# A change to a kernel

A Trainium2 kernel in raw Bass. Each change is traced through the code before it is run; then its result is given, and at the end why.

## The inputs

The reference program's inputs, by name, type and shape:

~~~text
x: float32 [1, 256, 512]
ctx_2048: float32 [1, 4096, 512]
L0_xattn_wq: float32 [512, 512]
L0_xattn_bq: float32 [512]
L0_xattn_wkv: float32 [1024, 512]
L0_xattn_bkv: float32 [1024]
L0_xattn_wp: float32 [512, 512]
L0_xattn_bp: float32 [512]
L0_attn_weight_qkv: float32 [3072, 512]
L0_attn_weight_proj: float32 [512, 2048]
L0_ffn_w_gate_up: float32 [4096, 512]
L0_ffn_w_down: float32 [512, 2048]
~~~

## The kernel

This version passes the check below. Parts that the changes do not touch are left out, as marked.

~~~python
from contextlib import ExitStack
import numpy as np
import concourse.bass as bass
from concourse import mybir
F32 = mybir.dt.float32
F32R = mybir.dt.float32r
BF16 = mybir.dt.bfloat16
ALU = mybir.AluOpType
ACT = mybir.ActivationFunctionType
AX = mybir.AxisListType
P = 128
N = 256
NT = N // P
# ... lines 14 to 27 left out
XSCALE = float(DH) ** -0.5
NKV = 4
QPG = 4
# ... lines 31 to 36 stand in the diff
EPS = 1e-5
CTX0 = 2
NCTX = M // D
# ... lines 40 to 42 left out
FF0 = SQ0 + 2 * NKV
FF_UNITS = 4
NSTREAM = FF0 + 3 * FF_UNITS
class Order:
    def __init__(self, eng, sem):
        self.eng, self.sem, self.base, self.n, self.start = eng, sem, 0, 0, 0
    def step(self, instruction):
        instruction.then_inc(self.sem, 1)
        self.n += 1
        self.eng.wait_ge(self.sem, self.base + self.n)
    def enter(self, done_before, i, steps):
        self.base, self.n, self.steps = done_before + i * steps, 0, steps
    def leave(self, done_before, iterations):
        assert self.n == self.steps, (self.n, self.steps)
        self.base, self.n = done_before + iterations * self.steps, 0
def positive(value):
    return not isinstance(value, int) or value > 0
def wait(eng, sem, value):
    if positive(value):
        eng.wait_ge(sem, value)
def perceiver(nc, x_in, stream, wq_in, wp_in, bias_cols, bias_rows, out):
    with ExitStack() as ctx:
        def sem(name):
            return ctx.enter_context(nc.semaphore(name))
        def sb(name, shape, dt, scope=None):
            return (scope or ctx).enter_context(nc.sbuf_tensor(name, shape, dt))
# ... lines 69 to 82 left out
        ident = sb("ident", [P, P], F32)
# ... lines 84 to 93 left out
        tok_inv = sb("tok_inv", [P, NT], F32)
        m_part = sb("m_part", [P, CHUNKS, NT], F32)
        neg_m = sb("neg_m", [P, NT], F32)
# ... lines 97 to 103 stand in the diff
        with ExitStack() as ab:
            v_all = sb("v_all", [P, H, MT, DH], F32, ab)
            with ExitStack() as prep:
# ... lines 107 to 137 left out
        with ExitStack() as cd:
            f_ring.append(sb("f_ring2", [P, KT, D], F32, cd))
            h_ring.append(sb("h_ring2", [P, KT, D], F32R, cd))
            l_ring.append(sb("l_ring2", [P, KT, D], F32R, cd))
            xt_h = sb("xt_h", [P, KT, N], F32R, cd)
            xt_l = sb("xt_l", [P, KT, N], F32R, cd)
# ... lines 144 to 150 stand in the diff
                vs_l = sb("vs_l", [P, NT, NKV * HD], F32R, c)
                vg_h = sb("vg_h", [P, NT, HD], F32R, c)
# ... lines 153 to 161 stand in the diff
                gate = sb("gate", [P, 2, D], F32, d)
                hid = sb("hid", [P, 2, D], F32, d)
                ht_h = sb("ht_h", [P, KT, N], F32R, d)
                ht_l = sb("ht_l", [P, KT, N], F32R, d)
        ps = ctx.enter_context(nc.psum_tensor("ps", [P, 8, 512], F32))
        def bank(i):
            return ps[:, i, :]
# ... lines 169 to 177 left out
        piece_h, piece_l, wv_loaded = sem("piece_h"), sem("piece_l"), sem("wv_loaded")
        x_loaded, rows_loaded, w_loaded = sem("x_loaded"), sem("rows_loaded"), [sem("w_loaded0"), sem("w_loaded1")]
        biases_loaded = sem("biases_loaded")
# ... lines 181 to 187 stand in the diff
        q_done, qh_ready, ql_ready = sem("q_done"), sem("qh_ready"), sem("ql_ready")
        q_stored = sem("q_stored")
        v_done, v_evac = sem("v_done"), sem("v_evac")
# ... lines 191 to 202 left out
        ot_evac, merge_done, o_done = sem("ot_evac"), sem("merge_done"), sem("o_done")
        proj_done = sem("proj_done")
# ... lines 205 to 211 stand in the diff
        pp_done = sem("pp_done")
        gu_done, gate_ready, hid_ready = sem("gu_done"), sem("gate_ready"), sem("hid_ready")
# ... lines 214 to 222 left out
        def high(act, s, which, loads):
            act.wait_ge(f_loaded[which], 16 * loads)
            nc.scalar.copy(h_ring[which][:], f_ring[which][:]).then_inc(h_ready, 1)
        def low(dve, s, which):
# ... lines 227 to 232 stand in the diff
        def wait_piece(eng, kt, piece, chunk, n):
            if kt < KT - 1:
# ... lines 235 to 237 left out
        def three_pass(out_ap, lh, ll, rh, rl, start, stop):
            nc.tensor.matmul(out_ap, lh, rh, start=start, stop=False)
            nc.tensor.matmul(out_ap, lh, rl, start=False, stop=False)
            return nc.tensor.matmul(out_ap, ll, rh, start=False, stop=stop)
        def row_statistics(order, t):
            order.step(nc.vector.bn_stats(stats[:, t, :], x_cur[:, t, :]))
            order.step(nc.vector.bn_aggr(mean_var[:, t, :], stats[:, t, :]))
            nc.vector.tensor_scalar_add(var_eps[:, t:t + 1], mean_var[:, t, 1:2], EPS).then_inc(var_ready, 1)
        def normalize_rows(dve, nth):
            for t in range(NT):
                dve.wait_ge(rstd_ready, NT * nth + t + 1)
                nc.vector.tensor_scalar(x_hat[:, t, :], x_cur[:, t, :], mean_var[:, t, 0:1], rstd[:, t:t + 1],
                                        ALU.subtract, ALU.mult).then_inc(xhat_ready, 1)
        def quantize(order, values, biggest, scale, inverse, tiles):
            order.step(nc.vector.tensor_reduce(biggest, values, axis=AX.X, op=ALU.max,
                                               apply_absolute_value=True))
            scales(order, biggest, scale, inverse)
            for t in range(tiles):
                order.step(nc.vector.tensor_scalar(values[:, t, :], values[:, t, :], inverse[:, t:t + 1],
                                                   MAGIC, ALU.mult, ALU.add))
            order.step(nc.vector.tensor_scalar(values, values, MAGIC, QMAX, ALU.subtract, ALU.min))
        def scales(order, biggest, scale, inverse):
            order.step(nc.vector.tensor_scalar(scale, biggest, 1.0 / QMAX, QMIN_SCALE, ALU.mult, ALU.max))
            order.step(nc.vector.reciprocal(inverse, scale))
        def quantize_tokens(order, values, tok_q, heads_maxima=None):
            order.step(nc.vector.tensor_reduce(amax[:], values[:] if heads_maxima is None else heads_maxima[:],
                                               axis=AX.X, op=ALU.max, apply_absolute_value=True))
            scales(order, amax[:], tok_s[:], tok_inv[:])
            for t in range(NT):
                order.step(nc.vector.tensor_scalar(values[:, t, :], values[:, t, :], tok_inv[:, t:t + 1],
                                                   MAGIC, ALU.mult, ALU.add))
                order.step(nc.vector.tensor_scalar(values[:, t, :], values[:, t, :], MAGIC, QMAX,
                                                   ALU.subtract, ALU.min))
                nc.vector.tensor_scalar_max(tok_q[:, t, :], values[:, t, :], -QMAX).then_inc(quant_ready, 1)
        def transpose_tokens(t, tok_q):
            to = bank(4 + t).bitcast(BF16).rearrange("p (k n) -> p k n", n=P)
            for kt in range(KT):
                last = nc.tensor.transpose(to[:, kt, :], tok_q[:, t, kt * P:(kt + 1) * P], ident_b[:])
            return last
        def is_last(g):
            return isinstance(g, int) and g == NKV - 1
        def is_last_unit(u):
            return isinstance(u, int) and u == FF_UNITS - 1
        def needs_third(u):
            return not isinstance(u, int) or u + 2 < FF_UNITS
        @block.sync
        def _(sp):
# ... lines 285 to 301 left out
            def load_q(to, done, h):
                for r, src in enumerate((qh_dram, qh_dram, ql_dram)):
                    sp.dma_start(to[r * DH:(r + 1) * DH, :].bitcast(F32), src[bass.ts(h, DH), :]).then_inc(done, 16)
# ... lines 305 to 385 left out
            with sp.Fori(1, FF_UNITS) as u:
                for k, which in enumerate((2, 0, 1)):
# ... lines 388 to 394 left out
        def _(pool):
            order = Order(pool, pool_order)
# ... lines 397 to 401 left out
            order.step(nc.gpsimd.memset(minus_half[:], -0.5))
            for tile in (ident, ident_b, pick):
                order.step(nc.gpsimd.memset(tile[:], 0.0))
            nc.gpsimd.memset(ones[:], 1.0).then_inc(consts_ready, 1)
            for tile in (ident, ident_b):
                nc.gpsimd.affine_select(out=tile[:], in_=tile[:], compare_op=ALU.not_equal, fill=1.0, base=0,
                                        pattern=[[-1, P]], channel_multiplier=1).then_inc(consts_ready, 1)
            for first in range(0, P, DH):
                order.step(nc.gpsimd.affine_select(out=pick[:, 0:DH], in_=pick[:, 0:DH], compare_op=ALU.not_equal,
                                                   fill=1.0, base=-first, pattern=[[-1, DH]], channel_multiplier=1))
                order.step(nc.gpsimd.affine_select(out=pick[:, DH:DH + 1], in_=pick[:, DH:DH + 1],
                                                   compare_op=ALU.not_equal, fill=1.0, base=-first,
                                                   pattern=[[-1, 1]], channel_multiplier=1))
# ... lines 415 to 422 left out
            def sum_chunks(h, p):
                for n, c in enumerate(SUM_CHUNKS[1:]):
                    pool.wait_ge(exp_done, 8 * h + c + 1)
                    if n == 0:
                        wait(pool, sums_used, h - 1)
                    else:
                        pool.wait_ge(sums_done, NSUMS * h + n)
                    nc.gpsimd.tensor_tensor(p_sum[:, p, :], p_ring[:, 0, :] if n == 0 else p_sum[:, p, :],
                                            p_ring[:, c % 4, :], ALU.add).then_inc(sums_done, 1)
# ... lines 432 to 436 left out
                sum_chunks(2 * i, 0)
                sum_chunks(2 * i + 1, 1)
# ... lines 439 to 445 stand in the diff
                wait(pool, av_done, 4 * g)
                nc.gpsimd.tensor_copy(vg_h[:], vs_h[:, :, bass.ts(g, HD)].bitcast(F32)).then_inc(vg_ready, 1)
                nc.gpsimd.tensor_copy(vg_l[:], vs_l[:, :, bass.ts(g, HD)].bitcast(F32)).then_inc(vg_ready, 1)
            def low_part(s, w):
                pool.wait_ge(h_ready, s + 1)
                nc.gpsimd.tensor_tensor(l_ring[w][:], f_ring[w][:], h_ring[w][:].bitcast(F32),
                                        ALU.subtract).then_inc(l_ready, 1)
            copy_group(0)
            with pool.Fori(0, NKV - 1) as g:
# ... lines 455 to 460 left out
        def _(act):
            for kt in range(KT):
                act.wait_ge(piece_loaded[kt], 32)
                for raw, h, _ in first_pieces(kt):
                    nc.scalar.copy(h, raw).then_inc(piece_h if kt < KT - 1 else h_ready, 1)
# ... lines 466 to 474 left out
            def evacuate_tokens(transposed_before, tok_t):
                for t in range(NT):
                    act.wait_ge(tr_done, transposed_before + t + 1)
                    nc.scalar.copy(tok_t[:, :, t * P:(t + 1) * P], bank(4 + t).bitcast(BF16).rearrange(
                        "p (k n) -> p k n", n=P)[:, 0:KT, :]).then_inc(tr_evac, 1)
            def evacuate_transposed(count, banks, to):
                act.wait_ge(tr_done, count)
                for i, b in enumerate(banks):
                    per = KT // len(banks)
                    nc.scalar.copy(to[:, per * i:per * (i + 1), :].rearrange("p k n -> p (k n)"),
                                   bank(b).bitcast(BF16)).then_inc(tr_evac, 1)
            def context_chunk(i, k):
                c = 2 * i + k
                first, second = (isinstance(i, int) and c == n for n in range(2))
                if not first:
                    act.wait_ge(v_done, 4 * c)
                    high(act, c + 3, 1 - k, i + 1)
                for g in range(KT):
                    act.wait_ge(k_done, 4 * c + g + 1)
                    wait(act, k_stored[g], 32 * c)
                    nc.scalar.activation(kh_buf[:, g, :], bank(g % 2), ACT.Identity,
                                         bias=biases[:, KT + g:KT + g + 1]).then_inc(kh_evac, 1)
                    if first and g == 1:
                        act.wait_ge(wv_loaded, 16)
                        nc.scalar.copy(wkv_h[1][:], wkv_raw[:, 1]).then_inc(h_ready, 1)
                if first:
# ... lines 501 to 504 left out
                for mt in range(4):
# ... lines 506 to 508 left out
                    nc.scalar.copy(v_all[:, :, 4 * c + mt, :],
                                   bank(2 + mt % 2).rearrange("p (h d) -> p h d", d=DH)).then_inc(v_evac, 1)
                if second:
                    act.wait_ge(row_done, 1)
                    nc.scalar.copy(swp_row[:], bank(5)).then_inc(row_evac, 1)
                    act.wait_ge(row_done, 2)
                    nc.scalar.copy(sx_row[:], bank(6)[:, 0:N]).then_inc(row_evac, 1)
# ... lines 516 to 520 left out
            def evacuate_output(h):
                act.wait_ge(sums_used, h + 1)
                nc.scalar.copy(o_t[:], bank(6)).then_inc(ot_evac, 1)
            def exponentials(h, first=False):
                for c in range(CHUNKS):
                    if c == 1 and not first:
                        evacuate_output(h - 1)
                    act.wait_ge(s_done, 8 * h + c + 1)
                    wait(act, pv_done, 8 * h + c - 3)
                    summed = SUMS_BEFORE[c]
                    if summed is not None:
                        wait(act, sums_done, NSUMS * h + summed)
                    nc.scalar.activation(p_ring[:, c % 4, :], ps[:, 2 * (c % 2):2 * (c % 2) + 2, :].rearrange(
                        "p b n -> p (b n)"), ACT.Exp, scale=XSCALE).then_inc(exp_done, 1)
            exponentials(0, first=True)
# ... lines 536 to 541 left out
            def normalized_high(nth):
                for u in range(2):
                    act.wait_ge(xt_done, 2 * nth + u + 1)
                    nc.scalar.copy(xt_h[:, 2 * u:2 * u + 2, :].rearrange("p k n -> p (k n)"),
                                   bank(6 + u)).then_inc(xth_ready, 1)
            def flat(ap):
                return ap.rearrange("p a n -> p (a n)")
            normalized_high(0)
            for u in range(2):
                act.wait_ge(lin_done, 1 + u)
                nc.scalar.copy(flat(kt_h[:, 2 * u:2 * u + 2, :]), bank(4 + u)).then_inc(linh_ready, 1)
            high(act, SQ0, 0, uses(SQ0))
            for t in range(NT):
# ... lines 555 to 575 stand in the diff
                def half_high(w, half):
                    if half == 0:
                        act.wait_ge(f_loaded[w], 16 * (g + SQ0 // 2 + w))
                    at = slice(half * KT // 2, (half + 1) * KT // 2)
                    ins = nc.scalar.copy(h_ring[w][:, at, :], f_ring[w][:, at, :])
                    if half == 1:
                        ins.then_inc(h_ready, 1)
# ... lines 583 to 589 stand in the diff
                exponential(2, g)
# ... lines 591 to 606 stand in the diff
                    half_high(1, 0)
                else:
                    high(act, FF0, 2, uses(FF0))
                transposed_high(3)
                output_high(2)
# ... lines 612 to 624 stand in the diff
            group(NKV - 1)
            act.wait_ge(pp_done, NT * NKV)
            high(act, FF0 + 2, 1, uses(FF0 + 2))
            normalized_high(1)
            def silu(u, v):
                act.wait_ge(gu_done, 4 * u + 2 * v + 1)
                wait(act, hid_ready, 2 * u + v - 1)
                nc.scalar.activation(gate[:, v, :], bank(v), ACT.Silu).then_inc(gate_ready, 1)
            def hidden_high(u, v):
                act.wait_ge(hid_ready, 2 * u + v + 1)
                if v == 0:
                    wait(act, down_done, NT * u)
                nc.scalar.copy(flat(ht_h[:, 2 * v:2 * v + 2, :]), hid[:, v, :]).then_inc(hth_ready, 1)
# ... lines 638 to 659 left out
        def _(dve):
            order = Order(dve, dve_order)
            for kt in range(KT):
                for n, (raw, h, l) in enumerate(first_pieces(kt)):
                    wait_piece(dve, kt, piece_h, h_ready, n + 1)
                    nc.vector.tensor_tensor(l, raw, h.bitcast(F32), ALU.subtract).then_inc(
# ... lines 666 to 674 left out
            def weight_and_token_rows():
                dve.wait_ge(consts_ready, 3)
                for o in range(KT):
                    nc.vector.tensor_scalar(diag[:, o, :], ident[:], wp_s[:, o:o + 1], None,
                                            ALU.mult).then_inc(diag_ready, 1)
                dve.wait_ge(row_done, 1)
                for t in range(NT):
                    nc.vector.tensor_scalar(diag[:, t, :], ident[:], tok_s[:, t:t + 1], None,
                                            ALU.mult).then_inc(diag_ready, 1)
            def split_queries():
                dve.wait_ge(row_evac, 2)
                for g in range(KT):
                    dve.wait_ge(q_done, g // 2 + 1)
                    at = slice((g % 2) * N, (g % 2 + 1) * N)
                    order.step(nc.vector.scalar_tensor_tensor(
                        out=q_f, in0=bank(7 if g < 2 else 4)[:, at], scalar=wq_s[:, g:g + 1], in1=sx_row[:],
                        op0=ALU.mult, op1=ALU.mult))
                    nc.vector.tensor_scalar(qh_buf[:, g, :].bitcast(F32R), q_f, biases[:, g:g + 1], None,
                                            ALU.add).then_inc(qh_ready, 1)
                    dve.wait_ge(qh_ready, g + 1)
                    nc.vector.scalar_tensor_tensor(out=ql_buf[:, g, :].bitcast(F32R), in0=q_f, scalar=biases[:, g:g + 1],
                                                   in1=qh_buf[:, g, :], op0=ALU.add,
                                                   op1=ALU.subtract).then_inc(ql_ready, 1)
                    dve.wait_ge(ql_ready, g + 1)
            def k_low(c, g):
                dve.wait_ge(kh_evac, 4 * c + g + 1)
                nc.vector.scalar_tensor_tensor(out=kl_buf[:, g, :], in0=bank(g % 2),
                                               scalar=biases[:, KT + g:KT + g + 1],
                                               in1=kh_buf[:, g, :].bitcast(F32), op0=ALU.add,
                                               op1=ALU.subtract).then_inc(kl_evac, 1)
# ... lines 705 to 707 left out
            nc.vector.tensor_tensor(wkv_l[1][:], wkv_raw[:, 1], wkv_h[1][:].bitcast(F32),
                                    ALU.subtract).then_inc(l_ready, 1)
# ... lines 710 to 732 left out
            def chunk_maxima(h, first, last, mc0=0):
                for j in range(first, last):
                    dve.wait_ge(max_done, 16 * h + 2 * mc0 + j + 1)
                    nc.vector.reduce_max(m_part[:, mc0 + j // NT, j % NT:j % NT + 1], bank(4 + j % 2),
                                         AX.X).then_inc(max_read, 1)
# ... lines 738 to 750 left out
            def negate_maximum(h):
# ... lines 752 to 754 left out
                order.step(nc.vector.tensor_reduce(neg_hl[:, :, 0].bitcast(F32R),
                                                   m_part[:].rearrange("p c t -> p t c"), axis=AX.X, op=ALU.max,
                                                   negate=True))
                for t in range(NT):
                    nc.vector.tensor_scalar(neg_hl[:, t, 1:2], neg_m[:, t:t + 1], neg_hl[:, t, 0:1], None,
                                            ALU.subtract).then_inc(negm_ready, 1)
# ... lines 761 to 764 left out
            def normalize_output(h):
                dve.wait_ge(merge_done, h + 1)
                order.step(nc.vector.reciprocal(r_den[:], bank(7).rearrange("p (t c) -> p t c", c=64)[:, 0:NT, DH]))
                for t in range(NT):
                    nc.vector.scalar_tensor_tensor(out=o_all[:, t, bass.ts(h, DH)], in0=bank(7)[:, 64 * t:64 * t + DH],
                                                   scalar=r_den[:, t:t + 1], in1=bv_row[:, bass.ts(h, DH)],
                                                   op0=ALU.mult, op1=ALU.add).then_inc(o_done, 1)
            def output_maximum(h):
                dve.wait_ge(o_done, NT * h + NT)
                order.step(nc.vector.tensor_reduce(a_part[:, :, h], o_all[:, :, bass.ts(h, DH)], axis=AX.X,
# ... lines 775 to 779 left out
            def head(h, p, next_ones=4):
                first = isinstance(h, int) and h == 0
                if next_ones is not None:
                    chunk_maxima(h + 1, 4, 12)
                if not first:
# ... lines 785 to 788 left out
                if not first:
# ... lines 790 to 794 left out
            with dve.Fori(0, H // 2 - 2) as i:
                order.enter(4, i, 8)
                head(2 * i + 1, 1)
                head(2 * i + 2, 0)
                order.leave(4, H // 2 - 2)
# ... lines 800 to 806 left out
            for t in range(NT):
                dve.wait_ge(proj_done, t + 1)
                order.step(nc.vector.scalar_tensor_tensor(out=x_hat[:, t, :], in0=bank(t), scalar=tok_s[:, t:t + 1],
                                                          in1=swp_row[:], op0=ALU.mult, op1=ALU.mult))
                order.step(nc.vector.tensor_tensor(x_cur[:, t, :], x_cur[:, t, :], x_hat[:, t, :], ALU.add))
                row_statistics(order, t)
            normalize_rows(dve, 1)
            def flat(ap):
                return ap.rearrange("p a n -> p (a n)")
            def low_of(to, whole, high_part, done):
                nc.vector.tensor_tensor(to, whole, high_part.bitcast(F32), ALU.subtract).then_inc(done, 1)
            def normalized_low(nth):
                for u in range(2):
                    dve.wait_ge(xth_ready, 2 * nth + u + 1)
                    low_of(flat(xt_l[:, 2 * u:2 * u + 2, :]), bank(6 + u), flat(xt_h[:, 2 * u:2 * u + 2, :]),
                           xtl_ready)
            normalized_low(0)
            for u in range(2):
                dve.wait_ge(linh_ready, 1 + u)
                low_of(flat(kt_l[:, 2 * u:2 * u + 2, :]), bank(4 + u), flat(kt_h[:, 2 * u:2 * u + 2, :]), linl_ready)
            low(dve, SQ0, 0)
            for t in range(NT):
# ... lines 829 to 903 stand in the diff
                row_statistics(order, t)
            normalize_rows(dve, 2)
# ... lines 906 to 909 left out
            def hidden(u, v):
                dve.wait_ge(gate_ready, 2 * u + v + 1)
                dve.wait_ge(gu_done, 4 * u + 2 * v + 2)
                nc.vector.tensor_tensor(hid[:, v, :], gate[:, v, :], bank(2 + v), ALU.mult).then_inc(hid_ready, 1)
            def hidden_low(u, v):
                dve.wait_ge(hth_ready, 2 * u + v + 1)
                low_of(flat(ht_l[:, 2 * v:2 * v + 2, :]), hid[:, v, :], flat(ht_h[:, 2 * v:2 * v + 2, :]),
# ... lines 917 to 935 left out
            for t in range(NT):
                dve.wait_ge(down_done, NT * (FF_UNITS - 1) + t + 1)
                nc.vector.tensor_tensor(x_cur[:, t, :], x_cur[:, t, :], bank(4 + t), ALU.add).then_inc(down_added, 1)
        @block.tensor
        def _(pe):
            def at128(t):
                return slice(t * P, (t + 1) * P)
# ... lines 943 to 945 left out
            def transpose_weights(which, banks):
                for kt in range(KT):
                    to = bank(banks[kt // 2]).bitcast(BF16)
                    for ot in range(KT):
                        last = nc.tensor.transpose(to[:, (kt % 2) * D + ot * P:(kt % 2) * D + (ot + 1) * P],
                                                   w_q[which][:, ot, at128(kt)], ident_b[:])
# ... lines 952 to 964 left out
            def project_queries():
# ... lines 966 to 972 left out
                for g in range(KT):
                    to = bank(7 if g < 2 else 4)[:, (g % 2) * N:(g % 2 + 1) * N]
                    for kt in range(KT):
                        last = nc.tensor.matmul(to, wq_t[:, kt, at128(g)], in_t[:, kt, :], start=kt == 0,
# ... lines 977 to 979 left out
            def maximum_tile(j, to, k_at, p, before):
                wait(pe, max_read, before - 1)
# ... lines 982 to 990 left out
            def context_chunk(i, k):
                c = 2 * i + k
                first, second, last_one = (isinstance(i, int) and c == n for n in (0, 1, NCTX - 1))
                if not first:
                    split_chunk(c + CTX0)
                for g in range(KT):
                    wait(pe, kl_evac, 4 * c + g - 1)
# ... lines 998 to 1008 left out
                for mt in range(4):
                    if second and mt == 3:
                        transpose_wp()
                    wait(pe, v_evac, 4 * c + mt - 1)
# ... lines 1013 to 1040 left out
            def maximum_rows(h):
                pe.wait_ge(negm_ready, NT * h + NT)
                wait(pe, o_done, NT * h - NT)
# ... lines 1044 to 1055 left out
            def scores(h, p, loads, c):
# ... lines 1057 to 1061 left out
                wait(pe, exp_done, 8 * h + c - 1)
# ... lines 1063 to 1067 left out
            def values(h, p, loads, c):
                pe.wait_ge(exp_done, 8 * h + c + 1)
                if c == 0:
                    pe.wait_ge(vh_loaded[p], 16 * loads)
                    wait(pe, ot_evac, h)
# ... lines 1073 to 1081 left out
            def denominators(probabilities):
                for k in range(4):
                    last = nc.tensor.matmul(bank(6)[k * DH:(k + 1) * DH, N:2 * N], ones_col[:],
                                            probabilities[:, k * N:(k + 1) * N], start=False, stop=False,
                                            skip_group_check=True)
                return last
            def head(h, p, loads, next_loads, after_loads, first=False):
                for i in range(4):
# ... lines 1090 to 1102 left out
                    if i == 1 and not first:
# ... lines 1104 to 1109 left out
                    elif not first:
# ... lines 1111 to 1115 left out
            head(0, 0, 1, 1, 2, first=True)
# ... lines 1117 to 1129 left out
            for t in range(NT):
                pe.wait_ge(tr_evac, 7 + t)
                for kt in range(KT):
                    last = nc.tensor.matmul(bank(t), out_t[:, kt, at128(t)], wp_t[:, kt, :], start=kt == 0,
                                            stop=kt == KT - 1)
                last.then_inc(proj_done, 1)
            def transpose_normalized(nth):
                for t in range(NT):
                    pe.wait_ge(xhat_ready, NT * nth + t + 1)
                    for kt in range(KT):
                        last = nc.tensor.transpose(
                            bank(6 + kt // 2)[:, (kt % 2) * N + t * P:(kt % 2) * N + (t + 1) * P],
                            x_hat[:, t, at128(kt)], ident[:])
                        if t == NT - 1 and kt % 2 == 1:
                            last.then_inc(xt_done, 1)
            def project_to_columns(w, u, to, after_norm=None):
                for v in range(2):
                    for kt in range(KT):
                        if after_norm is not None and v == 0 and kt % 2 == 0:
                            pe.wait_ge(xtl_ready, 2 * after_norm + kt // 2 + 1)
                        last = three_pass(to[:, v * N:(v + 1) * N], h_ring[w][:, kt, at128(2 * u + v)],
                                          l_ring[w][:, kt, at128(2 * u + v)], xt_h[:, kt, :], xt_l[:, kt, :],
# ... lines 1152 to 1158 left out
            for t in range(NT):
                pe.wait_ge(linl_ready, t + 1)
                for kt in range(KT):
                    last = three_pass(bank(4 + t), xt_h[:, kt, at128(t)], xt_l[:, kt, at128(t)],
                                      h_ring[1][:, kt, :], l_ring[1][:, kt, :], kt == 0, kt == KT - 1)
                last.then_inc(lin_done, 1)
            split_chunk(SQ0)
            for u in range(2):
                pe.wait_ge(linl_ready, 3 + u)
# ... lines 1168 to 1177 stand in the diff
                def next_query(u):
                    pe.wait_ge(linl_ready, 2 * g + 5 + u)
                    if u == 0:
                        split_chunk(2 * g + SQ0 + 1)
                    project_to_columns(1, u, bank(4 + u)).then_inc(lin_done, 1)
# ... lines 1183 to 1201 stand in the diff
                                      l_ring[w][:, j, :], first and j == 0, stop)
                def project_head(j):
# ... lines 1204 to 1208 left out
                if first:
# ... lines 1210 to 1212 left out
                if not first:
# ... lines 1214 to 1216 left out
                    if more:
# ... lines 1218 to 1221 left out
                if more:
# ... lines 1223 to 1225 left out
                if more:
# ... lines 1227 to 1231 left out
                if more:
# ... lines 1233 to 1236 left out
                if more:
# ... lines 1238 to 1252 left out
            with nc.tensor.Fori(1, NKV - 1) as g:
                group(g)
            group(NKV - 1)
            transpose_normalized(2)
            def gate_and_up(u, v, s, w, after_norm=None):
                split_chunk(s)
                wait(pe, hid_ready, 2 * u + v - 1)
                for q in range(2):
                    project_to_columns(w, q, bank(2 * q + v), after_norm if q == 0 else None).then_inc(gu_done, 1)
            def unit(u):
# ... lines 1263 to 1267 left out
                for half in range(2):
                    pe.wait_ge(htl_ready, 2 * u + half + 1)
                    for t in range(NT):
                        for kt in (2 * half, 2 * half + 1):
                            last = three_pass(bank(4 + t), ht_h[:, kt, at128(t)], ht_l[:, kt, at128(t)],
                                              h_ring[w][:, kt, :], l_ring[w][:, kt, :],
                                              isinstance(u, int) and u == 0 and kt == 0,
# ... lines 1275 to 1330 left out
~~~

## The check

Each version is built for the chip and then run in the instruction-level simulator with its race detector on. The run must end, and the outputs must be finite and agree with the reference within bounds. A version can fail by a data race, a semaphore race, a deadlock, NaN or inf, wrong values, a read of memory that it has not written, or a refusal by the build. The simulator fills memory that was never written with NaN and refuses most reads of bytes that still belong to an earlier tile.

## Change 1, to the kernel above

~~~diff
--- before.py
+++ after.py
@@ -31,6 +31,7 @@
 HD = 128
 SSCALE = float(HD) ** -0.5
 MASKED = -3.0e38
+BLOCKS = NT * (NT + 1) // 2
 MAGIC = 12582912.0
 QMAX = 127.0
 QMIN_SCALE = 1e-8
@@ -97,7 +98,6 @@
         neg_hl = sb("neg_hl", [P, NT, 2], F32)
         r_den = sb("r_den", [P, NT], F32)
         a_part = sb("a_part", [P, NT, H], F32)
-        s_max = sb("s_max", [P, 2, NT], F32)
         s_bias = sb("s_bias", [P, 2, NT], F32)
         s_sum = sb("s_sum", [P, 2, NT], F32)
         s_inv = sb("s_inv", [P, 2, NT], F32)
@@ -144,7 +144,9 @@
             out_q = sb("out_q", [P, NT, D], BF16, cd)
             out_t = sb("out_t", [P, KT, N], BF16, cd)
             with ExitStack() as c:
-                mask = sb("mask", [P, NT, N], F32, c)
+                mask = sb("mask", [P, P], F32, c)
+                mask_r = sb("mask_r", [P, P], F32R, c)
+                ident_r = sb("ident_r", [P, P], F32R, c)
                 kt_h = sb("kt_h", [P, NKV, N], F32R, c)
                 kt_l = sb("kt_l", [P, NKV, N], F32R, c)
                 vs_h = sb("vs_h", [P, NT, NKV * HD], F32R, c)
@@ -153,9 +155,9 @@
                 vg_l = sb("vg_l", [P, NT, HD], F32R, c)
                 qt_h = sb("qt_h", [P, QPG, N], F32R, c)
                 qt_l = sb("qt_l", [P, QPG, N], F32R, c)
-                probs = sb("probs", [P, 2, NT, N], F32, c)
-                pt_h = sb("pt_h", [P, 2, NT, N], F32R, c)
-                pt_l = sb("pt_l", [P, 2, NT, N], F32R, c)
+                probs = sb("probs", [P, 2, BLOCKS * P], F32, c)
+                pt_h = sb("pt_h", [P, 2, BLOCKS * P], F32R, c)
+                pt_l = sb("pt_l", [P, 2, BLOCKS * P], F32R, c)
                 ot_h = sb("ot_h", [P, QPG, N], F32R, c)
                 ot_l = sb("ot_l", [P, QPG, N], F32R, c)
             with ExitStack() as d:
@@ -181,7 +183,7 @@
         w_used = sem("w_used")
         consts_ready = sem("consts_ready")
         pool_order, dve_order = sem("pool_order"), sem("dve_order")
-        dve_order_b, dve_order_c, dve_order_d = sem("dve_order_b"), sem("dve_order_c"), sem("dve_order_d")
+        dve_order_b, dve_order_c = sem("dve_order_b"), sem("dve_order_c")
         var_ready, rstd_ready = sem("var_ready"), sem("rstd_ready")
         quant_ready, tr_done, tr_evac = sem("quant_ready"), sem("tr_done"), sem("tr_evac")
         diag_ready, row_done, row_evac = sem("diag_ready"), sem("row_done"), sem("row_evac")
@@ -205,7 +207,8 @@
         xhat_ready, xt_done, xth_ready, xtl_ready = sem("xhat_ready"), sem("xt_done"), sem("xth_ready"), sem("xtl_ready")
         mask_ready = sem("mask_ready")
         lin_done, linh_ready, linl_ready = sem("lin_done"), sem("linh_ready"), sem("linl_ready")
-        sc_done, sc_read, bias_ready = sem("sc_done"), sem("sc_read"), sem("bias_ready")
+        sc_done, bias_ready, inv_ready = sem("sc_done"), sem("bias_ready"), sem("inv_ready")
+        mask_rounded = sem("mask_rounded")
         pe_ready, pn_ready = sem("pe_ready"), sem("pn_ready")
         pt_done, pth_ready, ptl_ready = sem("pt_done"), sem("pth_ready"), sem("ptl_ready")
         vg_ready, av_done, oth_ready, otl_ready = sem("vg_ready"), sem("av_done"), sem("oth_ready"), sem("otl_ready")
@@ -227,6 +230,8 @@
             dve.wait_ge(h_ready, s + 1)
             nc.vector.tensor_tensor(l_ring[which][:], f_ring[which][:], h_ring[which][:].bitcast(F32),
                                     ALU.subtract).then_inc(l_ready, 1)
+        def seen_keys(st):
+            return slice(st * P, st * P + (st + 1) * P)
         def first_pieces(kt):
             return ((wkv_raw[:, 0, kt, :], wkv_h[0][:, kt, :], wkv_l[0][:, kt, :]),
                     (f_ring[0][:, kt, :], h_ring[0][:, kt, :], l_ring[0][:, kt, :]))
@@ -439,7 +444,7 @@
             pool.wait_ge(o_done, NT * H)
             order.step(nc.gpsimd.memset(mask[:], 0.0))
             nc.gpsimd.affine_select(out=mask[:], in_=mask[:], compare_op=ALU.is_ge, fill=MASKED, base=0,
-                                    pattern=[[P, NT], [-1, N]], channel_multiplier=1).then_inc(mask_ready, 1)
+                                    pattern=[[-1, P]], channel_multiplier=1).then_inc(mask_ready, 1)
             inverse_roots(1)
             pool.wait_ge(linl_ready, 4)
             def copy_group(g):
@@ -555,21 +560,30 @@
                 act.wait_ge(lin_done, 3 + t)
                 nc.scalar.copy(vs_h[:, t, :], bank(4 + t)).then_inc(linh_ready, 1)
             high(act, SQ0 + 1, 1, uses(SQ0 + 1))
+            def scaled_query(u):
+                nc.scalar.activation(flat(qt_h[:, 2 * u:2 * u + 2, :]), bank(4 + u), ACT.Copy,
+                                     scale=SSCALE).then_inc(linh_ready, 1)
             for u in range(2):
                 act.wait_ge(lin_done, 5 + u)
-                nc.scalar.copy(flat(qt_h[:, 2 * u:2 * u + 2, :]), bank(4 + u)).then_inc(linh_ready, 1)
+                scaled_query(u)
             def exponential(j, g):
-                act.wait_ge(bias_ready, 4 * g + j + 1)
+                wait(act, pt_done, 4 * g + j - 1)
+                act.wait_ge(bias_ready, 8 * g + 2 * j + 2)
                 for st in range(NT):
-                    nc.scalar.activation(probs[:, j % 2, st, :], probs[:, j % 2, st, :], ACT.Exp,
-                                         bias=s_bias[:, j % 2, st:st + 1], scale=SSCALE,
+                    nc.scalar.activation(probs[:, j % 2, seen_keys(st)], bank(j % 2)[:, seen_keys(st)], ACT.Exp,
+                                         bias=s_bias[:, j % 2, st:st + 1],
                                          accum_out=s_sum[:, j % 2, st:st + 1]).then_inc(pe_ready, 1)
+            def normalize(j, g):
+                act.wait_ge(inv_ready, 4 * g + j + 1)
+                for st in range(NT):
+                    nc.scalar.activation(probs[:, j % 2, seen_keys(st)], probs[:, j % 2, seen_keys(st)], ACT.Copy,
+                                         scale=s_inv[:, j % 2, st:st + 1]).then_inc(pn_ready, 1)
             def group(g):
                 first, more = isinstance(g, int) and g == 0, not is_last(g)
                 def transposed_high(j):
                     act.wait_ge(pt_done, 4 * g + j + 1)
                     wait(act, av_done, 4 * g + j - 1)
-                    nc.scalar.copy(flat(pt_h[:, j % 2]), bank(2)).then_inc(pth_ready, 1)
+                    nc.scalar.copy(pt_h[:, j % 2, :], bank(2)[:, 0:BLOCKS * P]).then_inc(pth_ready, 1)
                 def output_high(j):
                     act.wait_ge(av_done, 4 * g + j + 1)
                     nc.scalar.copy(ot_h[:, j, :], bank(3)[:, 0:N]).then_inc(oth_ready, 1)
@@ -583,7 +597,7 @@
                 def next_query(u):
                     act.wait_ge(lin_done, 2 * g + 7 + u)
                     act.wait_ge(sc_done, 4 * g + 2 * u + 2)
-                    nc.scalar.copy(flat(qt_h[:, 2 * u:2 * u + 2, :]), bank(4 + u)).then_inc(linh_ready, 1)
+                    scaled_query(u)
                 if first:
                     next_query(0)
                 transposed_high(0)
@@ -591,16 +605,20 @@
                 wait(act, pp_done, NT * g)
                 if more and not first:
                     half_high(0, 0)
+                normalize(2, g)
+                if more and not first:
                     half_high(0, 1)
                     next_query(0)
                 transposed_high(1)
                 output_high(0)
                 if first:
                     half_high(0, 0)
-                    half_high(0, 1)
                 exponential(3, g)
                 if more:
                     next_query(1)
+                normalize(3, g)
+                if first:
+                    half_high(0, 1)
                 transposed_high(2)
                 output_high(1)
                 if more:
@@ -612,13 +630,17 @@
                 if more:
                     exponential(0, g + 1)
                     half_high(1, 1)
+                    normalize(0, g + 1)
                 output_high(3)
                 if more:
                     exponential(1, g + 1)
+                    normalize(1, g + 1)
                 else:
                     high(act, FF0 + 1, 0, uses(FF0 + 1))
             for j in range(2):
                 exponential(j, 0)
+            for j in range(2):
+                normalize(j, 0)
             group(0)
             with act.Fori(1, NKV - 1) as g:
                 group(g)
@@ -829,75 +851,70 @@
                 dve.wait_ge(linh_ready, 3 + t)
                 low_of(vs_l[:, t, :], bank(4 + t), vs_h[:, t, :], linl_ready)
             low(dve, SQ0 + 1, 1)
+            def scaled_query_low(u):
+                nc.vector.scalar_tensor_tensor(out=flat(qt_l[:, 2 * u:2 * u + 2, :]), in0=bank(4 + u), scalar=SSCALE,
+                                               in1=flat(qt_h[:, 2 * u:2 * u + 2, :]).bitcast(F32), op0=ALU.mult,
+                                               op1=ALU.subtract).then_inc(linl_ready, 1)
+            nc.vector.tensor_copy(ident_r[:], ident[:]).then_inc(mask_rounded, 1)
+            dve.wait_ge(mask_ready, 1)
+            nc.vector.tensor_copy(mask_r[:], mask[:]).then_inc(mask_rounded, 1)
             for u in range(2):
                 dve.wait_ge(linh_ready, 5 + u)
-                low_of(flat(qt_l[:, 2 * u:2 * u + 2, :]), bank(4 + u), flat(qt_h[:, 2 * u:2 * u + 2, :]), linl_ready)
-            dve.wait_ge(mask_ready, 1)
-            order = Order(dve, dve_order_c)
-            def mask_and_maximum(j, g):
+                scaled_query_low(u)
+            def maximum(j, g):
                 dve.wait_ge(sc_done, 4 * g + j + 1)
-                wait(dve, pt_done, 4 * g + j - 1)
-                nc.vector.tensor_tensor(probs[:, j % 2], bank(j % 2).rearrange("p (t n) -> p t n", n=N),
-                                        mask[:], ALU.add).then_inc(sc_read, 1)
-                dve.wait_ge(sc_read, 4 * g + j + 1)
-                order.step(nc.vector.tensor_reduce(s_max[:, j % 2, :], probs[:, j % 2], axis=AX.X, op=ALU.max,
-                                                   negate=True))
-                nc.vector.tensor_scalar_mul(s_bias[:, j % 2, :], s_max[:, j % 2, :], SSCALE).then_inc(bias_ready, 1)
-            def normalize(j, g):
+                for st in range(NT):
+                    nc.vector.tensor_reduce(s_bias[:, j % 2, st:st + 1], bank(j % 2)[:, seen_keys(st)], axis=AX.X,
+                                            op=ALU.max, negate=True).then_inc(bias_ready, 1)
+            def invert(j, g):
                 dve.wait_ge(pe_ready, 8 * g + 2 * j + 2)
-                order.step(nc.vector.reciprocal(s_inv[:, j % 2, :], s_sum[:, j % 2, :]))
-                for st in range(NT):
-                    nc.vector.tensor_scalar(probs[:, j % 2, st, :], probs[:, j % 2, st, :],
-                                            s_inv[:, j % 2, st:st + 1], None, ALU.mult).then_inc(pn_ready, 1)
+                wait(dve, pn_ready, 8 * g + 2 * j - 2)
+                nc.vector.reciprocal(s_inv[:, j % 2, :], s_sum[:, j % 2, :]).then_inc(inv_ready, 1)
             def group(g):
                 first, more = isinstance(g, int) and g == 0, not is_last(g)
                 def transposed_low(j):
                     dve.wait_ge(pth_ready, 4 * g + j + 1)
-                    low_of(flat(pt_l[:, j % 2]), bank(2), flat(pt_h[:, j % 2]), ptl_ready)
+                    low_of(pt_l[:, j % 2, :], bank(2)[:, 0:BLOCKS * P], pt_h[:, j % 2, :], ptl_ready)
                 def output_low(j):
                     dve.wait_ge(oth_ready, 4 * g + j + 1)
                     low_of(ot_l[:, j, :], bank(3)[:, 0:N], ot_h[:, j, :], otl_ready)
                 def next_query(u):
                     dve.wait_ge(linh_ready, 2 * g + 7 + u)
-                    low_of(flat(qt_l[:, 2 * u:2 * u + 2, :]), bank(4 + u), flat(qt_h[:, 2 * u:2 * u + 2, :]),
-                           linl_ready)
+                    scaled_query_low(u)
                 if first:
                     next_query(0)
                 transposed_low(0)
-                mask_and_maximum(2, g)
-                normalize(2, g)
+                maximum(2, g)
+                invert(2, g)
                 if more and not first:
                     next_query(0)
                 transposed_low(1)
-                mask_and_maximum(3, g)
+                maximum(3, g)
                 output_low(0)
-                normalize(3, g)
                 if more:
                     next_query(1)
+                invert(3, g)
                 transposed_low(2)
                 output_low(1)
                 if more:
-                    mask_and_maximum(0, g + 1)
+                    maximum(0, g + 1)
                 transposed_low(3)
                 output_low(2)
                 if more:
-                    mask_and_maximum(1, g + 1)
+                    invert(0, g + 1)
+                    maximum(1, g + 1)
                 output_low(3)
                 if more:
-                    normalize(0, g + 1)
-                    normalize(1, g + 1)
+                    invert(1, g + 1)
             for j in range(2):
-                mask_and_maximum(j, 0)
+                maximum(j, 0)
             for j in range(2):
-                normalize(j, 0)
+                invert(j, 0)
             group(0)
-            before = order.n
             with dve.Fori(1, NKV - 1) as g:
-                order.enter(before - 8, g, 8)
                 group(g)
-                order.leave(before - 8, NKV - 1)
             group(NKV - 1)
-            order = Order(dve, dve_order_d)
+            order = Order(dve, dve_order_c)
             for t in range(NT):
                 dve.wait_ge(pp_done, NT * (NKV - 1) + t + 1)
                 order.step(nc.vector.tensor_tensor(x_cur[:, t, :], x_cur[:, t, :], bank(6 + t), ALU.add))
@@ -1168,10 +1185,15 @@
                 project_to_columns(0, u, bank(4 + u)).then_inc(lin_done, 1)
             def scores(j, g):
                 pe.wait_ge(linl_ready, 2 * g + 5 + j // 2)
-                wait(pe, sc_read, 4 * g + j - 1)
+                wait(pe, pe_ready, 8 * g + 2 * j - 2)
+                if isinstance(g, int) and g == 0 and j == 0:
+                    pe.wait_ge(mask_rounded, 2)
                 for st in range(NT):
-                    last = three_pass(bank(j % 2)[:, st * N:(st + 1) * N], qt_h[:, j, at128(st)],
-                                      qt_l[:, j, at128(st)], kt_h[:, g, :], kt_l[:, g, :], True, True)
+                    to = bank(j % 2)[:, seen_keys(st)]
+                    three_pass(to, qt_h[:, j, at128(st)], qt_l[:, j, at128(st)], kt_h[:, g, 0:(st + 1) * P],
+                               kt_l[:, g, 0:(st + 1) * P], True, True)
+                    last = nc.tensor.matmul(to[:, st * P:(st + 1) * P], ident_r[:], mask_r[:], start=False, stop=True,
+                                            skip_group_check=True)
                 last.then_inc(sc_done, 1)
             def group(g):
                 first, more = isinstance(g, int) and g == 0, not is_last(g)
@@ -1183,19 +1205,21 @@
                 def transpose_probs(j):
                     pe.wait_ge(pn_ready, 8 * g + 2 * j + 2)
                     wait(pe, ptl_ready, 4 * g + j)
-                    for tt in range(NT):
-                        for st in range(NT):
-                            last = nc.tensor.transpose(bank(2)[:, tt * N + st * P:tt * N + (st + 1) * P],
-                                                       probs[:, j % 2, st, at128(tt)], ident[:])
+                    for n, (tt, st) in enumerate(((0, 0), (0, 1), (1, 1))):
+                        last = nc.tensor.transpose(bank(2)[:, at128(n)], probs[:, j % 2, seen_keys(st)][:, at128(tt)],
+                                                   ident[:])
                     last.then_inc(pt_done, 1)
                 def values(j):
                     pe.wait_ge(ptl_ready, 4 * g + j + 1)
                     wait(pe, otl_ready, 4 * g + j)
                     if j == 0:
                         pe.wait_ge(vg_ready, 2 * g + 2)
-                    for tt in range(NT):
-                        last = three_pass(bank(3)[:, 0:N], vg_h[:, tt, :], vg_l[:, tt, :], pt_h[:, j % 2, tt, :],
-                                          pt_l[:, j % 2, tt, :], tt == 0, tt == NT - 1)
+                    three_pass(bank(3)[:, 0:N], vg_h[:, 0, :], vg_l[:, 0, :], pt_h[:, j % 2, 0:N], pt_l[:, j % 2, 0:N],
+                               True, True)
+                    pairs = ((vg_h, pt_h), (vg_h, pt_l), (vg_l, pt_h))
+                    for n, (v, pt) in enumerate(pairs):
+                        last = nc.tensor.matmul(bank(3)[:, P:N], v[:, 1, :], pt[:, j % 2, N:BLOCKS * P], start=False,
+                                                stop=n == 2, skip_group_check=True)
                     last.then_inc(av_done, 1)
                 def projection(t, j, w, stop=False):
                     return three_pass(bank(6 + t), ot_h[:, j, at128(t)], ot_l[:, j, at128(t)], h_ring[w][:, j, :],
~~~

### Trace

1. Hunks in order.
- Constants and buffers: `BLOCKS = 3`; `s_max` goes; `mask` shrinks to `[P, P]`; `mask_r` and `ident_r` are new F32R tiles; `probs`, `pt_h`, `pt_l` become `[P, 2, 384]`.
- Semaphores: `dve_order_d` and `sc_read` go; `inv_ready` and `mask_rounded` come.
- `seen_keys(st)`: 0:128 for st=0, 128:384 for st=1.
- Pool: the mask pattern becomes `[[-1, P]]`.
- ACT: queries scaled by `SSCALE`; `exponential` reads banks 0/1; `normalize` moves here; `half_high(0, 1)` moves in the first group.
- DVE: rounding copies, `scaled_query_low`, `maximum`, `invert`; order steps removed; the tail uses `dve_order_c`.
- PE: triangular scores plus a mask matmul in banks 0/1, three transposes in bank 2, split values in bank 3.

2. Mask operands. Pool keeps 0 where p - n >= 0, else -3.0e38, and increments `mask_ready`. DVE copies `ident` (its `consts_ready` wait of 3 is in `weight_and_token_rows`) and, after `dve.wait_ge(mask_ready, 1)`, copies `mask`. Each copy increments `mask_rounded`; PE waits for 2 before scores(0,0), and later scores follow on PE. Can the new wait stall DVE? Pool needs only `o_done, NT * H`, which DVE gave long before, and the mask precedes `inverse_roots(1)`. No cycle. The identity matmul gives 0 and -3.0e38, both finite; added scores keep it finite.

3. Memory aliasing. `mask_r` and `ident_r` lie at 0.5 and 1 KiB of scope c, bytes that the 2 KiB mask used to hold. DVE writes them after its `proj_done`, xt and lin chain, which follows the last attention accesses in `ab`. The scope d tile `gate` overlays them, but it is written by ACT after `gu_done`, behind the last scores on PE. Each tile of scope c moves down by 512 bytes, and the net total falls.

4. Scores accumulation. For st=0, `three_pass(..., True, True)` writes 0:128, then the mask matmul has `start=False`. Its columns' bits are set, so it adds. For st=1, `start=True` clears the bits of the whole bank: does that spoil st=0? The Trainium skill's PSUM page says the bits are cleared, not the data, and st=0 is already complete. Columns 128:384 are overwritten, then the mask adds on 256:384, the diagonal block. Keys are 0:128 and 0:256, both within `kt_h`. `sc_done` is on the last matmul, and matmuls complete in order.

5. Banks 0/1 and `s_bias`. scores(j) waits for `pe_ready` 8g+2j-2: g=0, j=2 gives 2, both exponentials of j=0; g=1, j=0 gives 6, through j=2 of group 0; g=3, j=3 gives 28, through j=1 of group 3. `maximum` increments `bias_ready` twice per head; `exponential` waits for 8g+2j+2, so DVE has left the bank before ACT reads it, and no two engines meet there. `maximum(j)` overwrites `s_bias[j % 2]` only after sc_done(j), hence after exponential(j-2). That closes the slot and the bank-conflict suspicion together.

6. `probs`, `s_sum`, `s_inv`. `exponential(j)` waits for `pt_done` 4g+j-1, the transpose of j-2, which followed `pn_ready` and `inv_ready` of j-2. So the old `probs` and `s_sum` readers are finished. `invert(j)` waits for `pe_ready` 8g+2j+2, and for `pn_ready` 8g+2j-2 before replacing `s_inv`. `normalize(j)` waits for `inv_ready` 4g+j+1, which also orders its in-place read behind ACT's own exponentials. The removed DVE order steps served `s_max` and `s_inv`; the consumers are now across engines, behind semaphores.

7. Layout. The transposes place (tt,st) = (0,0), (0,1), (1,1) at columns 0, 128, 256 of bank 2. For st=1, tt=1 the source is `probs` 256:384. `values` uses `pt` 0:256 with token tile 0 for all queries, then 256:384 with tile 1 into bank 3 columns 128:256. The first matmul of the former started the bank, so the latter accumulate. Dropped block (tt=1, st=0) is wholly masked. Bank 2 reuse still waits `ptl_ready`, bank 3 `otl_ready`, and `pt_h` waits `av_done`. Nothing unwritten is read: `probs`, `pt_h` and `pt_l` are filled over all 384 columns.

8. Arithmetic. High is the rounded SSCALE·q, low is SSCALE·q minus high. The exponential has no scale, and the bias is minus the maximum of scaled scores; softmax is unchanged. Diagonal entries are unmasked, so each sum is positive.

9. Operand legality. `ACT.Copy` with a `[P,1]` scale is the affine of ACTIVATE. `scalar_tensor_tensor` has one PSUM input and one SBUF input. All new SBUF matmul operands of F32R are written through F32R tiles. GpSimd touches no PSUM.

10. Deadlock, start. PE scores 0 and 1; DVE maximum 0, 1; ACT exponential 0, 1; DVE invert 0, 1; ACT normalize 0, 1. Linear.

11. Deadlock, middle trip g=1. ACT: transposed_high(0), exponential(2), `pp_done` wait, normalize(2), query 0, transposed_high(1), output_high(0), exponential(3), query 1, normalize(3), transposed_high(2). DVE: transposed_low(0), maximum(2), invert(2), query 0, transposed_low(1), maximum(3), output_low(0), query 1, invert(3), transposed_low(2). Every DVE need precedes on ACT and the reverse. Does transposing head 2 now hang on `pp_done`? It already needed `ptl_ready` of head 1, fed by ACT after that wait. Head 3 likewise needed transposed_high(2), after query 1.

12. Deadlock, group end. ACT: output_high(2), exponential(0,g+1), normalize(0,g+1), output_high(3), exponential(1,g+1), normalize(1,g+1). DVE: maximum(0,g+1), transposed_low(3), output_low(2), invert(0,g+1), maximum(1,g+1), output_low(3), invert(1,g+1). scores(1,g+1) needs exponential(3,g), long past. No ring among printed lines. For g = 3 the `more` branches drop out on both engines.

13. First group: `half_high(0, 1)` now follows query 1 and normalize(3). A PE wait for that chunk placed before query 1 would close a cycle. The PE order in lines 1204 to 1252 is left out, so this stays open. `h_ready` still rises in chunk order on ACT.

14. Removed names: `sc_read`, `s_max` and `dve_order_d` have no printed user left. `dve_order_c` has only the tail's `Order`, starting from zero as a fresh semaphore.

15. Weighing: no fault was found in the printed lines. The riskiest new access is ACT's read of banks 0/1 in `exponential`, closed against PE by `wait(pe, pe_ready, 8 * g + 2 * j - 2)` and against DVE by the `bias_ready` wait. The residual risk is a cycle through the unprinted PE order around the later `half_high(0, 1)`. The forecast is a pass.

Verdict before the run: it passes the check (chance of passing: 85 in 100).

### Result

The version passed the check. It also gave the right result on a Trainium2 chip.

## Why change 1 passed

A near version failed with a data race:

~~~text
PsumBankConflict: PSUM bank conflict (core 0): Activation READ(ps) and the earlier DVE READ(ps) both use PSUM bank 0, partitions 0-31, and nothing orders them: the earlier instruction is DVE instruction #550 and engine Activation is only synchronized with DVE instructions through #549.
Prior Instruction I-2237 : DVE TensorReduce out=[dt.float32@s_bias_set+1:[[4, 128], [1, 1]]] in=[dt.float32@ps_set+128:[[4096, 128], [1, 256]]] op=AluOpType.max axis=AxisListType.X negate=True  update:S[bias_ready]++1
[cut]
~~~

From that version to this one:

~~~diff
--- before.py
+++ after.py
@@ -569,6 +569,6 @@
             def exponential(j, g):
                 wait(act, pt_done, 4 * g + j - 1)
+                act.wait_ge(bias_ready, 8 * g + 2 * j + 2)
                 for st in range(NT):
-                    act.wait_ge(bias_ready, 8 * g + 2 * j + st + 1)
                     nc.scalar.activation(probs[:, j % 2, seen_keys(st)], bank(j % 2)[:, seen_keys(st)], ACT.Exp,
                                          bias=s_bias[:, j % 2, st:st + 1],
~~~

The riskiest access is new. `exponential` used to read `probs` in SBUF; now ACT reads `bank(j % 2)` directly, the bank from which `maximum` reduces on DVE.

`maximum(j, g)` makes two reductions and increments `bias_ready` after each: columns 0:128 for st=0, columns 128:384 for st=1. The passing version waits once, before its loop: `act.wait_ge(bias_ready, 8 * g + 2 * j + 2)`. At g=0, j=0 that is 2, so both DVE reads are over.

The near version waited for `8 * g + 2 * j + st + 1`, which is 1 for the first tile. That covers the bias that ACT needs but not the bank: DVE may still be reducing columns 128:384. The message names this pair: DVE #550, a `TensorReduce` from `ps_set+128` of 256 elements, and an Activation read of bank 0, synchronized with DVE only through #549.

Disjoint columns and two reads are no defence. The message states the conflict by bank and partitions. The Trainium skill's PSUM page says the same by bank and quadrant, and counts a ScalarE read against a VectorE read as a collision. By that page the near version would be at risk on a chip too; that was not run. Against PE, the bank is kept by `wait(pe, pe_ready, 8 * g + 2 * j - 2)`.

The trace in hindsight. The forecast was right. Step 5 decided it: `bias_ready` rises twice per head, so the wait for 8g+2j+2 means that "DVE has left the bank before ACT reads it". The near run breaks exactly there.

Step 3 has false words: "Each tile of scope c moves down by 512 bytes". Within the scope that holds from `kt_h` to `probs` only. `probs`, `pt_h` and `pt_l` each shrink from 4096 to 3072 bytes, so `pt_h` moves by 1536, `pt_l` by 2560, `ot_h` and `ot_l` by 3584.

Step 13 left a cycle open because the PE order is in left-out lines; the simulator pass settles it for this build.

To carry over. When an engine begins to read a PSUM bank directly, check that it waits for the last access of another engine to that bank, not merely for the value that it needs. Different columns and read against read still collide.
